# A change to a kernel

A Trainium2 kernel in Tile for eight cores. Each change is traced through the code before it is run; then its result is given, and at the end why.

## The inputs

From the reference program:

~~~python
kernel_name = 'mk_xattn_ffn_d1_seqx_r8_dc7007'
~~~

The reference program's inputs, by name, type and shape, before any split over the cores:

~~~text
x: bfloat16 [32, 64, 256]
ctx_2048: bfloat16 [32, 64, 256]
L0_xattn_Wq: bfloat16 [64, 64]
L0_xattn_bq: bfloat16 [64]
L0_xattn_Wk: bfloat16 [64, 64]
L0_xattn_bk: bfloat16 [64]
L0_xattn_Wv: bfloat16 [64, 64]
L0_xattn_bv: bfloat16 [64]
L0_xattn_Wo: bfloat16 [64, 64]
L0_xattn_bo: bfloat16 [64]
L0_ffn_w1: bfloat16 [704, 256]
L0_ffn_w2: bfloat16 [256, 704]
L0_ffn_w3: bfloat16 [704, 256]
~~~

## The kernel

This version passes the check below.

~~~python
import math
import ml_dtypes
import numpy as np
import concourse.bass as bass
import concourse.tile as tile
from concourse import mybir
F32 = mybir.dt.float32
BF16 = mybir.dt.bfloat16
F16 = mybir.dt.float16
ALU = mybir.AluOpType
ACTF = mybir.ActivationFunctionType
AX = mybir.AxisListType
NH, KC, T, C = 8, 8, 256, 64
HID = 704
HS = HID // 8
EPS = 1e-5
def input_shard_spec():
    ax = ("core_a", "core_b", "hbm")
    return {
        "x": (ax, None, None),
        "ctx_2048": (ax, None, None),
        "L0_ffn_w1": (ax, None),
        "L0_ffn_w3": (ax, None),
        "L0_ffn_w2": (None, ax),
    }
def _consts():
    inv = 1.0 / (10000.0 ** (np.arange(0, KC, 2, dtype=np.float32) / KC))
    ang = np.arange(T, dtype=np.float32)[None, :] * inv[:, None]
    cos, sin = np.cos(ang), np.sin(ang)
    r = np.arange(128) % 32
    f = r % 4
    qt = np.where((r < 16)[:, None], cos[f], sin[f])
    kt = np.where(((r // 8) % 2 == 0)[:, None], cos[f], sin[f])
    tabs = np.concatenate([qt, kt], axis=1).astype(np.float16)
    sel = np.zeros((2, 64, 256), np.float32)
    for h in range(NH):
        for rr in range(32):
            col = h * 32 + rr
            j = rr % 8
            for which in range(2):
                plain = (rr < 16) if which == 0 else ((rr // 8) % 2 == 0)
                if plain:
                    sel[which, h * 8 + j, col] = 1.0
                elif j < 4:
                    sel[which, h * 8 + j + 4, col] = -1.0
                else:
                    sel[which, h * 8 + j - 4, col] = 1.0
    pack = np.zeros((128, 1024), np.uint16)
    pack[0:64, 0:256] = sel[0].astype(ml_dtypes.bfloat16).view(np.uint16)
    pack[64:128, 0:256] = sel[1].astype(ml_dtypes.bfloat16).view(np.uint16)
    pack[:, 256:768] = tabs.view(np.uint16)
    pack[:, 768:896] = np.eye(128, dtype=np.float32).astype(ml_dtypes.bfloat16).view(np.uint16)
    pack[:, 896:1024] = np.eye(128, dtype=np.float16).view(np.uint16)
    return pack.view(ml_dtypes.bfloat16)
def kernel(tc, ins, outs):
    nc = tc.nc
    out = outs[0]
    pack_d = nc.inline_tensor(_consts(), "const_pack")
    ET = mybir.EngineType
    with (
        tc.sbuf_pool(name="cst", bufs=1) as cst,
        tc.sbuf_pool(name="wk", bufs=2) as wk,
        tc.sbuf_pool(name="pp", bufs=4) as ppool,
        tc.psum_pool(name="ps", bufs=3) as ps,
        tc.psum_pool(name="pso", bufs=1) as pso,
        tc.psum_pool(name="pss", bufs=2) as pss,
    ):
        xs = cst.tile([128, 2, T], BF16, name="xs")
        cs = cst.tile([128, 2, T], BF16, name="cs")
        pack = cst.tile([128, 1024], BF16, name="pack")
        wqk = cst.tile([128, 64], BF16, name="wqk")
        wvo = cst.tile([64, 2, 64], BF16, name="wvo")
        bqk = cst.tile([128, 1], BF16, name="bqk")
        bvo = cst.tile([128, 2], BF16, name="bvo")
        w13 = cst.tile([HS, 2, 256], BF16, name="w13")
        w2s = cst.tile([128, 2, HS], BF16, name="w2s")
        wmine = cst.tile([128, 608], BF16, name="wmine")
        wall = cst.tile([128, 8, 608], BF16, name="wall")
        wsum = cst.tile([128, 4], F32, name="wsum")
        wsums = cst.tile([128, 8, 4], F32, name="wsums")
        every = [cst.tile([128, 8, T], BF16, name=f"every{p}") for p in range(2)]
        mine = [cst.tile([128, T], BF16, name=f"mine{p}") for p in range(2)]
        cc_ctx = tc.collective(
            replica_groups=[list(range(8))],
            shared_outs=[wsums[:], wall[:], every[0][:], every[1][:]],
            sems=4,
        )
        def col(n):
            return ins[f"L0_xattn_{n}"][:].rearrange("(a b) -> a b", b=1)
        sel = pack[:, 0:256]
        tabs = pack[:, 256:768].bitcast(F16).rearrange("q (a t) -> q a t", a=2)
        idb = pack[:, 768:896]
        idh = pack[:, 896:1024].bitcast(F16)
        mhalf = cst.tile([128, 1], F32, name="mhalf")
        phalf = cst.tile([128, 1], F32, name="phalf")
        ones = cst.tile([128, 128], F32, name="ones")
        scr = cst.tile([128, 1], F32, name="scr")
        v9 = [cst.tile([128, 2, NH, 9], BF16, name=f"v9_{b}") for b in range(4)]
        woT = cst.tile([128, 128], F16, name="woT")
        poall = pso.tile([128, 2, 2, NH, 9], F32, name="poall")
        wqs = cst.tile([128, 256], F16, name="wqs")
        wks = cst.tile([128, 256], BF16, name="wks")
        wvT = cst.tile([128, 64], BF16, name="wvT")
        bias = cst.tile([128, 4], F32, name="bias")
        bo2 = cst.tile([128, 1], F32, name="bo2")
        kc = cst.tile([128, 3], F32, name="kc")
        wm = cst.tile([128, 3], F32, name="wm")
        wsc = cst.tile([128, 3], F32, name="wsc")
        xn = [cst.tile([128, T], F16, name=f"xn{p}") for p in range(2)]
        on = [cst.tile([128, 2, 128], F16, name=f"on{p}") for p in range(2)]
        S2 = (EPS / 127.0) ** 2
        def loads():
            nc.sync.dma_start(out=pack[:], in_=pack_d[:, :])
            nc.scalar.dma_start(out=wqk[64:128, :], in_=ins["L0_xattn_Wk"][:, :])
            nc.sync.dma_start(out=cs[:], in_=ins["ctx_2048"].rearrange("(p a) c t -> (a c) p t", a=2))
            nc.scalar.dma_start(out=xs[:], in_=ins["x"].rearrange("(p a) c t -> (a c) p t", a=2))
            nc.sync.dma_start(out=wqk[0:64, :], in_=ins["L0_xattn_Wq"][:, :])
            nc.sync.dma_start(out=bqk[64:128, :], in_=col("bk"))
            nc.sync.dma_start(out=bqk[0:64, :], in_=col("bq"))
            nc.sync.dma_start(out=wvo[:, 0, :], in_=ins["L0_xattn_Wv"][:, :])
            nc.sync.dma_start(out=wvo[:, 1, :], in_=ins["L0_xattn_Wo"][:, :])
            for i, n in enumerate(("bv", "bo")):
                for d in range(2):
                    nc.sync.dma_start(out=bvo[d * 64 : d * 64 + 64, i : i + 1], in_=col(n))
            nc.gpsimd.dma_start(out=w13[:, 0, :], in_=ins["L0_ffn_w1"][:, :])
            nc.gpsimd.dma_start(out=w13[:, 1, :], in_=ins["L0_ffn_w3"][:, :])
            nc.gpsimd.dma_start(out=w2s[:], in_=ins["L0_ffn_w2"].rearrange("(k q) h -> q k h", q=128))
        def fills():
            nc.vector.memset(mhalf[:], -0.5)
            nc.vector.memset(phalf[:], 0.5)
            nc.scalar.activation(out=scr[:], in_=mhalf[:], func=ACTF.Exp)
            nc.vector.memset(ones[:], 1.0)
            nc.vector.memset(wsum[:], 0.0)
            for b in range(4):
                nc.vector.memset(v9[b][:], 1.0)
            nc.vector.memset(wmine[:], 0.0)
            nc.vector.memset(woT[:], 0.0)
        def ln_stats(src, nm):
            st = wk.tile([128, 6], F32, name="st" + nm)
            mv = wk.tile([128, 2], F32, name="mv" + nm)
            nc.vector.bn_stats(out=st[:], in_=src)
            nc.vector.bn_aggr(out=mv[:], in_=st[:])
            return mv
        def ln1_a(p):
            mv = ln_stats(xs[:, p, :], "1")
            ve = wk.tile([128, 1], F32, name="ve1")
            rs = wk.tile([128, 1], F32, name="rs1")
            nc.vector.tensor_scalar(out=ve[:], in0=mv[:, 1:2], scalar1=EPS, scalar2=None, op0=ALU.add)
            nc.gpsimd.tensor_tensor(out=rs[:], in0=ve[:], in1=mhalf[:], op=ALU.pow)
            return mv, rs
        def ln1_b(p, mv, rs, eng):
            eng.tensor_scalar(out=xn[p][:], in0=xs[:, p, :], scalar1=mv[:, 0:1], scalar2=rs[:], op0=ALU.subtract, op1=ALU.mult)
        def prep_qk():
            for which, dst in ((1, wks), (0, wqs)):
                w = slice(which * 64, which * 64 + 64)
                pqk = ps.tile([128, 512], F32, name="pqk", tag="m")
                for d in range(2):
                    nc.tensor.matmul(pqk[d * 64 : d * 64 + 64, 0:256], lhsT=wqk[w, :], rhs=sel[w, :], start=True, stop=True)
                for j in range(2):
                    nc.tensor.matmul(pqk[:, 256 + j : 257 + j], lhsT=sel[w, j * 128 : j * 128 + 128], rhs=bqk[w, :], start=True, stop=True)
                nc.vector.tensor_copy(out=dst[:], in_=pqk[:, 0:256])
                nc.vector.tensor_copy(out=bias[:, which * 2 : which * 2 + 2], in_=pqk[:, 256:258])
                yield
        def prep_vo():
            pvo = ps.tile([128, 512], F32, name="pvo", tag="m")
            for d in range(2):
                nc.tensor.matmul(pvo[d * 64 : d * 64 + 64, 0:64], lhsT=wvo[:, 0, :], rhs=idb[0:64, 0:64], start=True, stop=True)
                nc.tensor.matmul(pvo[d * 64 : d * 64 + 64, 64:128], lhsT=wvo[:, 1, :], rhs=idb[0:64, 0:64], start=True, stop=True)
            nc.vector.tensor_copy(out=wvT[:], in_=pvo[:, 0:64])
            for d in range(2):
                s = slice(d * 64, d * 64 + 64)
                nc.vector.tensor_copy(out=woT[s, s], in_=pvo[s, 64:128])
        def prep_bo():
            pbo = ps.tile([128, 512], F32, name="pbo", tag="m")
            nc.tensor.matmul(pbo[:, 0:1], lhsT=woT[:], rhs=bvo[:, 0:1], start=True, stop=True)
            nc.vector.tensor_tensor(out=bo2[:], in0=pbo[:, 0:1], in1=bvo[:, 1:2], op=ALU.add)
        strips = [[[cst.tile([128, T], F16, name=f"st{b}{w}{j}") for j in range(2)] for w in range(2)] for b in range(4)]
        def rope(b, which, j):
            p, a = b // 2, b % 2
            s = slice(a * 64, a * 64 + 64)
            pj = ps.tile([128, T], F32, name="pj", tag="m")
            src = cs[s, p, :] if which else xn[p][s, :]
            nc.tensor.matmul(pj[:], lhsT=(wks if which else wqs)[s, j * 128 : j * 128 + 128], rhs=src, start=True, stop=True)
            nc.vector.scalar_tensor_tensor(
                out=strips[b][which][j][:], in0=pj[:], scalar=bias[:, which * 2 + j : which * 2 + j + 1],
                in1=tabs[:, which, :], op0=ALU.add, op1=ALU.mult,
            )
        def vproj(b):
            p, a = b // 2, b % 2
            s = slice(a * 64, a * 64 + 64)
            pv = ps.tile([128, 2, 64], F32, name="pv", tag="m")
            for st in range(2):
                nc.tensor.matmul(pv[:, st, :], lhsT=cs[s, p, st * 128 : st * 128 + 128], rhs=wvT[s, :], start=True, stop=True)
            nc.vector.tensor_copy(
                out=v9[b][:, :, :, 0:8].rearrange("q a h c -> q (a h) c"),
                in_=pv[:].rearrange("q a (h c) -> q (a h) c", c=8),
            )
        pS, pe = {}, {}
        def scores(e):
            b, hp = e // 4, e % 4
            pS[e] = pss.tile([128, 2, 2, T], F32, name="pS", tag="s")
            for st in range(2):
                for hh in range(2):
                    h = hp * 2 + hh
                    r = slice((h % 4) * 32, (h % 4) * 32 + 32)
                    nc.tensor.matmul(
                        pS[e][:, hh, st, :], lhsT=strips[b][1][h // 4][r, st * 128 : st * 128 + 128],
                        rhs=strips[b][0][h // 4][r, :], start=True, stop=True,
                        tile_position=((h % 4) * 32, 0),
                    )
        def expo(e):
            pe[e] = ppool.tile([128, 2, 2, T], BF16, name="pe")
            nc.scalar.activation(out=pe[e][:], in_=pS[e][:], func=ACTF.Exp, scale=1.0 / math.sqrt(KC))
        def pv_mm(e):
            b, hp = e // 4, e % 4
            for hh in range(2):
                h = hp * 2 + hh
                for tt in range(2):
                    for st in range(2):
                        nc.tensor.matmul(
                            poall[:, b % 2, tt, h, :], lhsT=pe[e][:, hh, st, tt * 128 : tt * 128 + 128],
                            rhs=v9[b][:, st, h, :], start=st == 0, stop=st == 1,
                        )
        def normalise(b):
            p, a = b // 2, b % 2
            po = poall[:, a]
            rd = wk.tile([128, 16], F32, name="rd")
            nc.vector.reciprocal(out=rd[:], in_=po.rearrange("q a h c -> q (a h) c")[:, :, 8])
            for tt in range(2):
                nc.vector.tensor_tensor(
                    out=on[p][:, tt, a * 64 : a * 64 + 64].rearrange("q (h c) -> q h c", c=8),
                    in0=po[:, tt, :, 0:8],
                    in1=rd[:, tt * 8 : tt * 8 + 8].unsqueeze(2).broadcast_to([128, 8, 8]), op=ALU.mult,
                )
        def ffn(p, aux):
            tail = p == 1
            pt = ps.tile([128, 2, 128], F16, name="ptO", tag="m")
            for tt in range(2):
                nc.tensor.transpose(pt[:, tt, :], on[p][:, tt, :], idh)
            oT = wk.tile([128, T], F16, name="oT")
            nc.vector.tensor_copy(out=oT[:], in_=pt[:].rearrange("q a b -> q (a b)"))
            px = ps.tile([128, T], F32, name="px", tag="m")
            nc.tensor.matmul(px[:], lhsT=woT[:], rhs=oT[:], start=True, stop=True)
            yield
            x1 = wk.tile([128, T], F32, name="x1")
            nc.vector.scalar_tensor_tensor(out=x1[:], in0=px[:], scalar=bo2[:], in1=xs[:, p, :], op0=ALU.add, op1=ALU.add)
            mv = ln_stats(x1[:], "2")
            ve = wk.tile([128, 1], F32, name="ve2")
            nc.vector.tensor_scalar(out=ve[:], in0=mv[:, 1:2], scalar1=EPS, scalar2=S2, op0=ALU.add, op1=ALU.mult)
            se = wk.tile([128, 1], F32, name="se")
            nc.gpsimd.tensor_tensor(out=se[:], in0=ve[:], in1=phalf[:], op=ALU.pow)
            xc = wk.tile([128, T], F32, name="xc")
            aux.tensor_scalar(out=xc[:], in0=x1[:], scalar1=mv[:, 0:1], scalar2=None, op0=ALU.subtract)
            yield
            am = wk.tile([128, 1], F32, name="am")
            nc.vector.tensor_reduce(out=am[:], in_=xc[:], axis=AX.X, op=ALU.max, apply_absolute_value=True)
            ac = wk.tile([128, 1], F32, name="ac")
            nc.vector.tensor_scalar(out=ac[:], in0=am[:], scalar1=1.0 / 127.0, scalar2=se[:], op0=ALU.mult, op1=ALU.max)
            ra = wk.tile([128, 1], F32, name="ra")
            nc.vector.reciprocal(out=ra[:], in_=ac[:])
            xq = wk.tile([128, T], F16, name="xq")
            aux.tensor_scalar(out=xq[:], in0=xc[:], scalar1=ra[:], scalar2=1536.0, op0=ALU.mult, op1=ALU.add)
            yield
            ptx = ps.tile([128, 2, 128], F16, name="ptx", tag="m")
            for dk in range(2):
                nc.tensor.transpose(ptx[:, dk, :], xq[:, dk * 128 : dk * 128 + 128], idh)
            rse = wk.tile([128, 1], F32, name="rse")
            nc.vector.reciprocal(out=rse[:], in_=se[:])
            isx = wk.tile([128, 1], F32, name="isx")
            nc.vector.tensor_scalar(out=isx[:], in0=ac[:], scalar1=rse[:], scalar2=EPS / 127.0, op0=ALU.mult, op1=ALU.mult)
            xqT = wk.tile([128, 2, 128], BF16, name="xqT")
            nc.vector.tensor_scalar(out=xqT[:], in0=ptx[:], scalar1=-1536.0, scalar2=None, op0=ALU.add)
            cc = wk.tile([128, 2], F32, name="cc")
            nc.vector.tensor_scalar(out=cc[:, 0:1], in0=isx[:], scalar1=kc[:, 0:1], scalar2=0.5, op0=ALU.mult, op1=ALU.mult)
            nc.vector.tensor_scalar(out=cc[:, 1:2], in0=isx[:], scalar1=isx[:], scalar2=kc[:, 1:2], op0=ALU.mult, op1=ALU.mult)
            yield
            rc = wk.tile([128, 1], F32, name="rc")
            nc.vector.reciprocal(out=rc[:], in_=cc[:, 1:2])
            ec = wk.tile([128, 1], F32, name="ec")
            nc.vector.tensor_scalar(out=ec[:], in0=rc[:], scalar1=EPS / 127.0, scalar2=None, op0=ALU.mult)
            g = wk.tile([128, HID], F32, name="g")
            mg = wk.tile([128, 2], F32, name="mg")
            if tail:
                p1t = pss.tile([128, 2, 512], F32, name="p1t", tag="s")
                p3t = pss.tile([128, 2, 512], F32, name="p3t", tag="s")
            pp = []
            for ch in range(2):
                if tail:
                    p1, p3 = p1t[:, ch, 0:352], p3t[:, ch, 0:352]
                else:
                    p1 = ps.tile([128, 352], F32, name="p1", tag="m")[:]
                    p3 = ps.tile([128, 352], F32, name="p3", tag="m")[:]
                pp.append((p1, p3))
                for dst, wo in ((p1, 0), (p3, 176)):
                    for dk in range(2):
                        nc.tensor.matmul(
                            dst, lhsT=xqT[:, dk, :],
                            rhs=wall[:, ch * 4 : ch * 4 + 4, wo + dk * 88 : wo + dk * 88 + 88],
                            start=dk == 0, stop=dk == 1,
                        )
                if not tail:
                    yield
                    yield from act(p, ch, p1, p3, cc, g, mg)
            if tail:
                for ch in range(2):
                    yield from act(p, ch, *pp[ch], cc, g, mg)
            t0 = wk.tile([128, 1], F32, name="t0")
            nc.vector.tensor_scalar(out=t0[:], in0=mg[:, 0:1], scalar1=1.0 / 127.0, scalar2=ec[:], op0=ALU.mult, op1=ALU.max)
            t1 = wk.tile([128, 1], F32, name="t1")
            nc.vector.tensor_scalar(out=t1[:], in0=mg[:, 1:2], scalar1=1.0 / 127.0, scalar2=t0[:], op0=ALU.mult, op1=ALU.max)
            rh = wk.tile([128, 1], F32, name="rh")
            nc.vector.reciprocal(out=rh[:], in_=t1[:])
            c2 = wk.tile([128, 1], F32, name="c2")
            hq = wk.tile([128, HID], F16, name="hq")
            if tail:
                nc.vector.tensor_scalar(out=hq[:, 0:352], in0=g[:, 0:352], scalar1=rh[:], scalar2=1536.0, op0=ALU.mult, op1=ALU.add)
                nc.scalar.activation(out=hq[:, 352:704], in_=g[:, 352:704], func=ACTF.Copy, scale=rh[:], bias=1536.0)
            else:
                for ch in range(2):
                    o = slice(ch * 352, ch * 352 + 352)
                    aux.tensor_scalar(out=hq[:, o], in0=g[:, o], scalar1=rh[:], scalar2=1536.0, op0=ALU.mult, op1=ALU.add)
            nc.vector.tensor_scalar(out=c2[:], in0=t1[:], scalar1=cc[:, 1:2], scalar2=kc[:, 2:3], op0=ALU.mult, op1=ALU.mult)
            yield
            hqT = wk.tile([HS, 8, 128], BF16, name="hqT")
            pths = [ps.tile([HS, 4, 128], F16, name="pth", tag="m") for _ in range(2)]
            for ch in range(2):
                for k in range(4):
                    kk = ch * 4 + k
                    nc.tensor.transpose(pths[ch][:, k, :], hq[:, kk * HS : kk * HS + HS], idh)
                if tail and ch == 1:
                    nc.scalar.activation(out=hqT[:, 4:8, :], in_=pths[1][:], func=ACTF.Copy, bias=-1536.0)
                else:
                    nc.vector.tensor_scalar(out=hqT[:, ch * 4 : ch * 4 + 4, :], in0=pths[ch][:], scalar1=-1536.0, scalar2=None, op0=ALU.add)
            yield
            py = ps.tile([128, T], F32, name="py", tag="m")
            for k in range(8):
                nc.tensor.matmul(py[:], lhsT=hqT[:, k, :], rhs=wall[0:HS, k, 352:608], start=k == 0, stop=k == 7)
            nc.vector.scalar_tensor_tensor(out=mine[p][:], in0=py[:], scalar=c2[:], in1=x1[:], op0=ALU.mult, op1=ALU.add)
            yield
        def act(p, ch, p1, p3, cc, g, mg):
            o = slice(ch * 352, ch * 352 + 352)
            th = wk.tile([128, 352], F32, name="th")
            nc.scalar.activation(out=th[:], in_=p1, func=ACTF.Tanh, scale=cc[:, 0:1])
            u = wk.tile([128, 352], F32, name="u")
            nc.vector.scalar_tensor_tensor(out=u[:], in0=th[:], scalar=1.0, in1=p1, op0=ALU.add, op1=ALU.mult)
            nc.vector.tensor_tensor(out=g[:, o], in0=u[:], in1=p3, op=ALU.mult)
            nc.vector.tensor_reduce(out=mg[:, ch : ch + 1], in_=g[:, o], axis=AX.X, op=ALU.max, apply_absolute_value=True)
            yield
        def wsum_local(cc):
            junk = wk.tile([128, 256], BF16, name="junk")
            for i in range(2):
                nc.scalar.activation(out=junk[0:HS, :], in_=w13[:, i, :], func=ACTF.Abs, accum_out=wsum[0:HS, i : i + 1])
            nc.scalar.activation(out=junk[:, 0:176], in_=w2s[:].rearrange("q a b -> q (a b)"), func=ACTF.Abs, accum_out=wsum[:, 2:3])
            inc = cc.remote_dma_broadcast_einops(wsums[:], wsum[:], remote_sem=cc.sems[0], repeat="R p f -> S p R f")
            cc.wait_inc(cc.sems[0], inc, acquire=[wsums[:]])
        def wquant(cc):
            pw = ps.tile([128, 512], F32, name="pw", tag="m")
            nc.tensor.matmul(pw[:, 0:32], lhsT=ones[:], rhs=wsums[:].rearrange("q r f -> q (r f)"), start=True, stop=True)
            wt = wk.tile([128, 3], F32, name="wt")
            nc.vector.tensor_reduce(out=wt[:], in_=pw[:, 0:32].rearrange("q (r f) -> q f r", f=4)[:, 0:3, :], axis=AX.X, op=ALU.add)
            nc.vector.tensor_scalar(out=wm[:], in0=wt[:], scalar1=1.0 / (HID * 256), scalar2=EPS, op0=ALU.mult, op1=ALU.max)
            nc.vector.reciprocal(out=wsc[:], in_=wm[:])
            yield
            for i in range(2):
                nc.gpsimd.tensor_scalar(out=w13[:, i, :], in0=w13[:, i, :], scalar1=wsc[0:HS, i : i + 1], scalar2=192.0, op0=ALU.mult, op1=ALU.add)
            f2 = w2s[:].rearrange("q a b -> q (a b)")
            nc.gpsimd.tensor_scalar(out=f2, in0=f2, scalar1=wsc[:, 2:3], scalar2=192.0, op0=ALU.mult, op1=ALU.add)
            nc.gpsimd.tensor_tensor(out=kc[:, 0:1], in0=wm[:, 0:1], in1=ones[:, 0:1], op=ALU.mult)
            nc.gpsimd.tensor_scalar(out=kc[:, 1:2], in0=wm[:, 0:1], scalar1=wm[:, 1:2], scalar2=0.5, op0=ALU.mult, op1=ALU.mult)
            nc.gpsimd.tensor_tensor(out=kc[:, 2:3], in0=wm[:, 2:3], in1=ones[:, 0:1], op=ALU.mult)
            yield
            f13 = w13[:].rearrange("q a b -> q (a b)")
            nc.vector.tensor_scalar(out=f13, in0=f13, scalar1=193.0, scalar2=191.0, op0=ALU.min, op1=ALU.max)
            nc.vector.tensor_scalar(out=f2, in0=f2, scalar1=193.0, scalar2=191.0, op0=ALU.min, op1=ALU.max)
            yield
            pt = ps.tile([128, 1024], BF16, name="ptw", tag="m")
            for i in range(2):
                for dk in range(2):
                    o = i * 176 + dk * 88
                    nc.tensor.transpose(pt[:, o : o + 88], w13[:, i, dk * 128 : dk * 128 + 128], idb[0:HS, 0:HS])
            for dk in range(2):
                nc.tensor.transpose(pt[0:HS, 352 + dk * 128 : 352 + dk * 128 + 128], w2s[:, dk, :], idb)
            nc.vector.tensor_scalar(out=wmine[:, 0:352], in0=pt[:, 0:352], scalar1=-192.0, scalar2=None, op0=ALU.add)
            nc.vector.tensor_scalar(out=wmine[0:HS, 352:608], in0=pt[0:HS, 352:608], scalar1=-192.0, scalar2=None, op0=ALU.add)
            inc = cc.remote_dma_broadcast_einops(wall[:], wmine[:], remote_sem=cc.sems[1], repeat="R p f -> S p R f")
            cc.wait_inc(cc.sems[1], inc, acquire=[wall[:]])
            yield
        def gather(cc, p):
            inc = cc.remote_dma_broadcast_einops(every[p][:], mine[p][:], remote_sem=cc.sems[2 + p], repeat="R p f -> S p R f")
            cc.wait_inc(cc.sems[2 + p], inc, acquire=[every[p][:]])
            dst = out.rearrange("(r p a) c t -> p (a c) r t", p=2, a=2)
            nc.sync.dma_start(out=dst[p], in_=every[p][:])
        with cc_ctx as cc, tc.manual_schedule(engines={ET.PE, ET.Activation, ET.DVE, ET.Pool, ET.SP}):
            loads()
            fills()
            qk = prep_qk()
            next(qk)
            st0 = ln1_a(0)
            rope(0, 1, 0)
            next(qk)
            ln1_b(0, *st0, nc.vector)
            st1 = ln1_a(1)
            ln1_b(1, *st1, nc.gpsimd)
            rope(0, 0, 0)
            scores(0)
            wsum_local(cc)
            expo(0)
            scores(1)
            expo(1)
            rope(0, 1, 1)
            rope(0, 0, 1)
            prep_vo()
            vproj(0)
            wq = wquant(cc)
            f0 = ffn(0, nc.gpsimd)
            f1 = ffn(1, nc.vector)
            side = {
                0: [lambda: rope(1, 1, 0), lambda: rope(1, 0, 0)],
                1: [],
                2: [lambda: rope(1, 1, 1), lambda: rope(1, 0, 1)],
                3: [lambda: vproj(1), lambda: next(wq)],
                4: [lambda: normalise(0), lambda: rope(2, 1, 0), lambda: rope(2, 0, 0), lambda: next(wq)],
                5: [lambda: prep_bo()],
                6: [lambda: rope(2, 1, 1), lambda: rope(2, 0, 1), lambda: next(wq)],
                7: [lambda: vproj(2), lambda: next(wq)],
                8: [lambda: normalise(1), lambda: rope(3, 1, 0), lambda: rope(3, 0, 0), lambda: next(f0)],
                9: [lambda: next(f0)],
                10: [lambda: rope(3, 1, 1), lambda: rope(3, 0, 1), lambda: next(f0)],
                11: [lambda: vproj(3), lambda: next(f0)],
                12: [lambda: normalise(2), lambda: next(f0)],
                13: [lambda: next(f0)],
                14: [lambda: next(f0)],
                15: [lambda: next(f0)],
            }
            for e in range(16):
                if e + 2 < 16:
                    scores(e + 2)
                pv_mm(e)
                if e + 2 < 16:
                    expo(e + 2)
                for f in side[e]:
                    f()
            normalise(3)
            next(f1)
            next(f0)
            next(f1)
            next(f0)
            next(f0)
            gather(cc, 0)
            for _ in f1:
                pass
            gather(cc, 1)
~~~

## The check

Each version is built for the chip and then run in the instruction-level simulator with its race detector on. The run must end, and the outputs must be finite and agree with the reference within bounds. A version can fail by a data race, a semaphore race, a deadlock, NaN or inf, wrong values, a read of memory that it has not written, or a refusal by the build. The simulator fills memory that was never written with NaN and refuses most reads of bytes that still belong to an earlier tile. Tile gives a tile its slot at its first write; tiles of one tag take their slots in the order in which the code first writes them, while other ready work may be reordered; a deadlock over slots is found when the kernel is built. The race detector takes semaphore waits and drains, with what follows from them, as order. Queue order serves between TensorE's matmuls and transposes, except in the row-tile case below; on another engine it does not order a compute instruction's write after an earlier compute instruction's read, whatever the distance. It also counts as data races, when nothing orders them, two engines on one PSUM bank and 32-partition quadrant, reads included; two matmuls from different row tiles of one tiling mode into one bank and quadrant; and two Pool instructions in which different Q7 cores both read or both write the same 16 partitions, the cores being counted from each operand's start partition. A wait on an engine's compute instruction covers its earlier compute instructions. Most reads of SBUF or PSUM bytes last written under another tensor's name are refused, padding included.

## Change 1, to the kernel above

~~~diff
--- before.py
+++ after.py
@@ -61,7 +61,8 @@
         tc.sbuf_pool(name="cst", bufs=1) as cst,
         tc.sbuf_pool(name="wk", bufs=2) as wk,
         tc.sbuf_pool(name="pp", bufs=4) as ppool,
-        tc.psum_pool(name="ps", bufs=3) as ps,
+        tc.psum_pool(name="ps", bufs=1) as ps,
+        tc.psum_pool(name="pj", bufs=1) as pjp,
         tc.psum_pool(name="pso", bufs=1) as pso,
         tc.psum_pool(name="pss", bufs=2) as pss,
     ):
@@ -95,6 +96,7 @@
         phalf = cst.tile([128, 1], F32, name="phalf")
         ones = cst.tile([128, 128], F32, name="ones")
         scr = cst.tile([128, 1], F32, name="scr")
+        wrm = cst.tile([128, 512], BF16, name="wrm")
         v9 = [cst.tile([128, 2, NH, 9], BF16, name=f"v9_{b}") for b in range(4)]
         woT = cst.tile([128, 128], F16, name="woT")
         poall = pso.tile([128, 2, 2, NH, 9], F32, name="poall")
@@ -110,11 +112,11 @@
         on = [cst.tile([128, 2, 128], F16, name=f"on{p}") for p in range(2)]
         S2 = (EPS / 127.0) ** 2
         def loads():
-            nc.sync.dma_start(out=pack[:], in_=pack_d[:, :])
-            nc.scalar.dma_start(out=wqk[64:128, :], in_=ins["L0_xattn_Wk"][:, :])
+            nc.sync.dma_start(out=xs[:], in_=ins["x"].rearrange("(p a) c t -> (a c) p t", a=2))
+            nc.scalar.dma_start(out=pack[:], in_=pack_d[:, :])
+            nc.sync.dma_start(out=wqk[0:64, :], in_=ins["L0_xattn_Wq"][:, :])
+            nc.sync.dma_start(out=wqk[64:128, :], in_=ins["L0_xattn_Wk"][:, :])
             nc.sync.dma_start(out=cs[:], in_=ins["ctx_2048"].rearrange("(p a) c t -> (a c) p t", a=2))
-            nc.scalar.dma_start(out=xs[:], in_=ins["x"].rearrange("(p a) c t -> (a c) p t", a=2))
-            nc.sync.dma_start(out=wqk[0:64, :], in_=ins["L0_xattn_Wq"][:, :])
             nc.sync.dma_start(out=bqk[64:128, :], in_=col("bk"))
             nc.sync.dma_start(out=bqk[0:64, :], in_=col("bq"))
             nc.sync.dma_start(out=wvo[:, 0, :], in_=ins["L0_xattn_Wv"][:, :])
@@ -126,6 +128,7 @@
             nc.gpsimd.dma_start(out=w13[:, 1, :], in_=ins["L0_ffn_w3"][:, :])
             nc.gpsimd.dma_start(out=w2s[:], in_=ins["L0_ffn_w2"].rearrange("(k q) h -> q k h", q=128))
         def fills():
+            nc.vector.memset(wrm[:], 0.0)
             nc.vector.memset(mhalf[:], -0.5)
             nc.vector.memset(phalf[:], 0.5)
             nc.scalar.activation(out=scr[:], in_=mhalf[:], func=ACTF.Exp)
@@ -150,17 +153,21 @@
             return mv, rs
         def ln1_b(p, mv, rs, eng):
             eng.tensor_scalar(out=xn[p][:], in0=xs[:, p, :], scalar1=mv[:, 0:1], scalar2=rs[:], op0=ALU.subtract, op1=ALU.mult)
-        def prep_qk():
-            for which, dst in ((1, wks), (0, wqs)):
-                w = slice(which * 64, which * 64 + 64)
-                pqk = ps.tile([128, 512], F32, name="pqk", tag="m")
-                for d in range(2):
-                    nc.tensor.matmul(pqk[d * 64 : d * 64 + 64, 0:256], lhsT=wqk[w, :], rhs=sel[w, :], start=True, stop=True)
-                for j in range(2):
-                    nc.tensor.matmul(pqk[:, 256 + j : 257 + j], lhsT=sel[w, j * 128 : j * 128 + 128], rhs=bqk[w, :], start=True, stop=True)
-                nc.vector.tensor_copy(out=dst[:], in_=pqk[:, 0:256])
-                nc.vector.tensor_copy(out=bias[:, which * 2 : which * 2 + 2], in_=pqk[:, 256:258])
-                yield
+        def warm(dst, n):
+            for _ in range(n):
+                nc.tensor.matmul(dst, lhsT=wrm[:, 0:128], rhs=wrm[:, 0 : dst.shape[-1]], start=True, stop=True)
+        pqk = {}
+        def prep_w(which, pool, tag):
+            w = slice(which * 64, which * 64 + 64)
+            pqk[which] = pool.tile([128, 512], F32, name="pqk", tag=tag)
+            for d in range(2):
+                nc.tensor.matmul(pqk[which][d * 64 : d * 64 + 64, 0:256], lhsT=wqk[w, :], rhs=sel[w, :], start=True, stop=True)
+            nc.scalar.activation(out=(wks if which else wqs)[:], in_=pqk[which][:, 0:256], func=ACTF.Copy)
+        def prep_b(which):
+            w = slice(which * 64, which * 64 + 64)
+            for j in range(2):
+                nc.tensor.matmul(pqk[which][:, 256 + j : 257 + j], lhsT=sel[w, j * 128 : j * 128 + 128], rhs=bqk[w, :], start=True, stop=True)
+            nc.vector.tensor_copy(out=bias[:, which * 2 : which * 2 + 2], in_=pqk[which][:, 256:258])
         def prep_vo():
             pvo = ps.tile([128, 512], F32, name="pvo", tag="m")
             for d in range(2):
@@ -174,16 +181,16 @@
             pbo = ps.tile([128, 512], F32, name="pbo", tag="m")
             nc.tensor.matmul(pbo[:, 0:1], lhsT=woT[:], rhs=bvo[:, 0:1], start=True, stop=True)
             nc.vector.tensor_tensor(out=bo2[:], in0=pbo[:, 0:1], in1=bvo[:, 1:2], op=ALU.add)
-        strips = [[[cst.tile([128, T], F16, name=f"st{b}{w}{j}") for j in range(2)] for w in range(2)] for b in range(4)]
-        def rope(b, which, j):
-            p, a = b // 2, b % 2
-            s = slice(a * 64, a * 64 + 64)
-            pj = ps.tile([128, T], F32, name="pj", tag="m")
-            src = cs[s, p, :] if which else xn[p][s, :]
-            nc.tensor.matmul(pj[:], lhsT=(wks if which else wqs)[s, j * 128 : j * 128 + 128], rhs=src, start=True, stop=True)
+        strips = [[[cst.tile([128, 2, T], F16, name=f"st{p}{w}{j}") for j in range(2)] for w in range(2)] for p in range(2)]
+        def rope(p, which, j):
+            pj = pjp.tile([128, 2, 512], F32, name="pj", tag="j")
+            for a in range(2):
+                s = slice(a * 64, a * 64 + 64)
+                src = cs[s, p, :] if which else xn[p][s, :]
+                nc.tensor.matmul(pj[:, a, 0:T], lhsT=(wks if which else wqs)[s, j * 128 : j * 128 + 128], rhs=src, start=True, stop=True)
             nc.vector.scalar_tensor_tensor(
-                out=strips[b][which][j][:], in0=pj[:], scalar=bias[:, which * 2 + j : which * 2 + j + 1],
-                in1=tabs[:, which, :], op0=ALU.add, op1=ALU.mult,
+                out=strips[p][which][j][:], in0=pj[:, :, 0:T], scalar=bias[:, which * 2 + j : which * 2 + j + 1],
+                in1=tabs[:, which, :].unsqueeze(1).broadcast_to([128, 2, T]), op0=ALU.add, op1=ALU.mult,
             )
         def vproj(b):
             p, a = b // 2, b % 2
@@ -196,16 +203,17 @@
                 in_=pv[:].rearrange("q a (h c) -> q (a h) c", c=8),
             )
         pS, pe = {}, {}
-        def scores(e):
+        def scores(e, nw=1):
             b, hp = e // 4, e % 4
             pS[e] = pss.tile([128, 2, 2, T], F32, name="pS", tag="s")
+            warm(pS[e][:, 0].rearrange("q a t -> q (a t)"), nw)
             for st in range(2):
                 for hh in range(2):
                     h = hp * 2 + hh
                     r = slice((h % 4) * 32, (h % 4) * 32 + 32)
                     nc.tensor.matmul(
-                        pS[e][:, hh, st, :], lhsT=strips[b][1][h // 4][r, st * 128 : st * 128 + 128],
-                        rhs=strips[b][0][h // 4][r, :], start=True, stop=True,
+                        pS[e][:, hh, st, :], lhsT=strips[b // 2][1][h // 4][r, b % 2, st * 128 : st * 128 + 128],
+                        rhs=strips[b // 2][0][h // 4][r, b % 2, :], start=True, stop=True,
                         tile_position=((h % 4) * 32, 0),
                     )
         def expo(e):
@@ -232,14 +240,32 @@
                     in0=po[:, tt, :, 0:8],
                     in1=rd[:, tt * 8 : tt * 8 + 8].unsqueeze(2).broadcast_to([128, 8, 8]), op=ALU.mult,
                 )
+        def absmax(dst, src, pool):
+            if pool:
+                n = src.shape[-1]
+                cur = src
+                k = 0
+                while n % 2 == 0 and n > 44:
+                    n //= 2
+                    nxt = wk.tile([128, n], F32, name=f"fold{n}")
+                    nc.gpsimd.tensor_tensor(out=nxt[:], in0=cur[:, 0:n], in1=cur[:, n : 2 * n], op=ALU.abs_max)
+                    cur = nxt[:]
+                src = cur
+            nc.vector.tensor_reduce(out=dst, in_=src, axis=AX.X, op=ALU.max, apply_absolute_value=True)
         def ffn(p, aux):
             tail = p == 1
+            tiny = nc.vector if tail else nc.gpsimd
+            if tail:
+                p13 = [pss.tile([128, 2, 512], F32, name=f"p13_{ch}", tag="s") for ch in range(2)]
+                wdst = p13[0][:, 0, :]
             pt = ps.tile([128, 2, 128], F16, name="ptO", tag="m")
             for tt in range(2):
                 nc.tensor.transpose(pt[:, tt, :], on[p][:, tt, :], idh)
             oT = wk.tile([128, T], F16, name="oT")
             nc.vector.tensor_copy(out=oT[:], in_=pt[:].rearrange("q a b -> q (a b)"))
-            px = ps.tile([128, T], F32, name="px", tag="m")
+            px = pjp.tile([128, T], F32, name="px", tag="j")
+            if tail:
+                warm(wdst, 2)
             nc.tensor.matmul(px[:], lhsT=woT[:], rhs=oT[:], start=True, stop=True)
             yield
             x1 = wk.tile([128, T], F32, name="x1")
@@ -253,7 +279,7 @@
             aux.tensor_scalar(out=xc[:], in0=x1[:], scalar1=mv[:, 0:1], scalar2=None, op0=ALU.subtract)
             yield
             am = wk.tile([128, 1], F32, name="am")
-            nc.vector.tensor_reduce(out=am[:], in_=xc[:], axis=AX.X, op=ALU.max, apply_absolute_value=True)
+            absmax(am[:], xc[:], not tail)
             ac = wk.tile([128, 1], F32, name="ac")
             nc.vector.tensor_scalar(out=ac[:], in0=am[:], scalar1=1.0 / 127.0, scalar2=se[:], op0=ALU.mult, op1=ALU.max)
             ra = wk.tile([128, 1], F32, name="ra")
@@ -262,52 +288,69 @@
             aux.tensor_scalar(out=xq[:], in0=xc[:], scalar1=ra[:], scalar2=1536.0, op0=ALU.mult, op1=ALU.add)
             yield
             ptx = ps.tile([128, 2, 128], F16, name="ptx", tag="m")
+            if tail:
+                warm(wdst, 9)
             for dk in range(2):
                 nc.tensor.transpose(ptx[:, dk, :], xq[:, dk * 128 : dk * 128 + 128], idh)
             rse = wk.tile([128, 1], F32, name="rse")
             nc.vector.reciprocal(out=rse[:], in_=se[:])
             isx = wk.tile([128, 1], F32, name="isx")
-            nc.vector.tensor_scalar(out=isx[:], in0=ac[:], scalar1=rse[:], scalar2=EPS / 127.0, op0=ALU.mult, op1=ALU.mult)
+            tiny.tensor_scalar(out=isx[:], in0=ac[:], scalar1=rse[:], scalar2=EPS / 127.0, op0=ALU.mult, op1=ALU.mult)
             xqT = wk.tile([128, 2, 128], BF16, name="xqT")
             nc.vector.tensor_scalar(out=xqT[:], in0=ptx[:], scalar1=-1536.0, scalar2=None, op0=ALU.add)
             cc = wk.tile([128, 2], F32, name="cc")
-            nc.vector.tensor_scalar(out=cc[:, 0:1], in0=isx[:], scalar1=kc[:, 0:1], scalar2=0.5, op0=ALU.mult, op1=ALU.mult)
-            nc.vector.tensor_scalar(out=cc[:, 1:2], in0=isx[:], scalar1=isx[:], scalar2=kc[:, 1:2], op0=ALU.mult, op1=ALU.mult)
-            yield
-            rc = wk.tile([128, 1], F32, name="rc")
-            nc.vector.reciprocal(out=rc[:], in_=cc[:, 1:2])
-            ec = wk.tile([128, 1], F32, name="ec")
-            nc.vector.tensor_scalar(out=ec[:], in0=rc[:], scalar1=EPS / 127.0, scalar2=None, op0=ALU.mult)
+            tiny.tensor_scalar(out=cc[:, 0:1], in0=isx[:], scalar1=kc[:, 0:1], scalar2=0.5, op0=ALU.mult, op1=ALU.mult)
+            tiny.tensor_scalar(out=cc[:, 1:2], in0=isx[:], scalar1=isx[:], scalar2=kc[:, 1:2], op0=ALU.mult, op1=ALU.mult)
+            yield
             g = wk.tile([128, HID], F32, name="g")
             mg = wk.tile([128, 2], F32, name="mg")
-            if tail:
-                p1t = pss.tile([128, 2, 512], F32, name="p1t", tag="s")
-                p3t = pss.tile([128, 2, 512], F32, name="p3t", tag="s")
-            pp = []
-            for ch in range(2):
-                if tail:
-                    p1, p3 = p1t[:, ch, 0:352], p3t[:, ch, 0:352]
-                else:
-                    p1 = ps.tile([128, 352], F32, name="p1", tag="m")[:]
-                    p3 = ps.tile([128, 352], F32, name="p3", tag="m")[:]
-                pp.append((p1, p3))
-                for dst, wo in ((p1, 0), (p3, 176)):
+            def mm1(ch, t):
+                for dst, wo in ((t[:, 0, 0:352], 0), (t[:, 1, 0:352], 176)):
                     for dk in range(2):
                         nc.tensor.matmul(
                             dst, lhsT=xqT[:, dk, :],
                             rhs=wall[:, ch * 4 : ch * 4 + 4, wo + dk * 88 : wo + dk * 88 + 88],
                             start=dk == 0, stop=dk == 1,
                         )
-                if not tail:
+            def act(ch, t):
+                o = slice(ch * 352, ch * 352 + 352)
+                th = wk.tile([128, 352], F32, name="th")
+                nc.scalar.activation(out=th[:], in_=t[:, 0, 0:352], func=ACTF.Tanh, scale=cc[:, 0:1])
+                yield
+                u = wk.tile([128, 352], F32, name="u")
+                nc.vector.scalar_tensor_tensor(out=u[:], in0=th[:], scalar=1.0, in1=t[:, 0, 0:352], op0=ALU.add, op1=ALU.mult)
+                nc.vector.tensor_tensor(out=g[:, o], in0=u[:], in1=t[:, 1, 0:352], op=ALU.mult)
+            rc = wk.tile([128, 1], F32, name="rc")
+            ec = wk.tile([128, 1], F32, name="ec")
+            if tail:
+                for ch in range(2):
+                    mm1(ch, p13[ch])
+                acts = [act(ch, p13[ch]) for ch in range(2)]
+                for a in acts:
+                    next(a)
+                nc.vector.reciprocal(out=rc[:], in_=cc[:, 1:2])
+                tiny.tensor_scalar(out=ec[:], in0=rc[:], scalar1=EPS / 127.0, scalar2=None, op0=ALU.mult)
+                for ch in range(2):
+                    for _ in acts[ch]:
+                        pass
+                    absmax(mg[:, ch : ch + 1], g[:, ch * 352 : ch * 352 + 352], False)
+            else:
+                for ch in range(2):
+                    t = pjp.tile([128, 2, 512], F32, name="p13", tag="j")
+                    mm1(ch, t)
                     yield
-                    yield from act(p, ch, p1, p3, cc, g, mg)
-            if tail:
-                for ch in range(2):
-                    yield from act(p, ch, *pp[ch], cc, g, mg)
-            t0 = wk.tile([128, 1], F32, name="t0")
-            nc.vector.tensor_scalar(out=t0[:], in0=mg[:, 0:1], scalar1=1.0 / 127.0, scalar2=ec[:], op0=ALU.mult, op1=ALU.max)
+                    for _ in act(ch, t):
+                        yield
+                nc.vector.reciprocal(out=rc[:], in_=cc[:, 1:2])
+                tiny.tensor_scalar(out=ec[:], in0=rc[:], scalar1=EPS / 127.0, scalar2=None, op0=ALU.mult)
+                absmax(mg[:, 0:1], g[:], True)
+            yield
+            t0 = ec
+            if tail:
+                t0 = wk.tile([128, 1], F32, name="t0")
+                nc.vector.tensor_scalar(out=t0[:], in0=mg[:, 1:2], scalar1=1.0 / 127.0, scalar2=ec[:], op0=ALU.mult, op1=ALU.max)
             t1 = wk.tile([128, 1], F32, name="t1")
-            nc.vector.tensor_scalar(out=t1[:], in0=mg[:, 1:2], scalar1=1.0 / 127.0, scalar2=t0[:], op0=ALU.mult, op1=ALU.max)
+            nc.vector.tensor_scalar(out=t1[:], in0=mg[:, 0:1], scalar1=1.0 / 127.0, scalar2=t0[:], op0=ALU.mult, op1=ALU.max)
             rh = wk.tile([128, 1], F32, name="rh")
             nc.vector.reciprocal(out=rh[:], in_=t1[:])
             c2 = wk.tile([128, 1], F32, name="c2")
@@ -319,32 +362,32 @@
                 for ch in range(2):
                     o = slice(ch * 352, ch * 352 + 352)
                     aux.tensor_scalar(out=hq[:, o], in0=g[:, o], scalar1=rh[:], scalar2=1536.0, op0=ALU.mult, op1=ALU.add)
-            nc.vector.tensor_scalar(out=c2[:], in0=t1[:], scalar1=cc[:, 1:2], scalar2=kc[:, 2:3], op0=ALU.mult, op1=ALU.mult)
+            tiny.tensor_scalar(out=c2[:], in0=t1[:], scalar1=cc[:, 1:2], scalar2=kc[:, 2:3], op0=ALU.mult, op1=ALU.mult)
             yield
             hqT = wk.tile([HS, 8, 128], BF16, name="hqT")
-            pths = [ps.tile([HS, 4, 128], F16, name="pth", tag="m") for _ in range(2)]
+            if tail:
+                warm(wdst, 9)
+                pths = [ps.tile([HS, 4, 128], F16, name="pth", tag="m"), pjp.tile([HS, 4, 128], F16, name="pth2", tag="j")]
+            else:
+                pth = ps.tile([HS, 8, 128], F16, name="pth", tag="m")
+                pths = [pth[:, 0:4, :], pth[:, 4:8, :]]
             for ch in range(2):
                 for k in range(4):
                     kk = ch * 4 + k
                     nc.tensor.transpose(pths[ch][:, k, :], hq[:, kk * HS : kk * HS + HS], idh)
+            for ch in range(2):
                 if tail and ch == 1:
                     nc.scalar.activation(out=hqT[:, 4:8, :], in_=pths[1][:], func=ACTF.Copy, bias=-1536.0)
                 else:
-                    nc.vector.tensor_scalar(out=hqT[:, ch * 4 : ch * 4 + 4, :], in0=pths[ch][:], scalar1=-1536.0, scalar2=None, op0=ALU.add)
-            yield
-            py = ps.tile([128, T], F32, name="py", tag="m")
+                    nc.vector.tensor_scalar(out=hqT[:, ch * 4 : ch * 4 + 4, :], in0=pths[ch][:, :, :], scalar1=-1536.0, scalar2=None, op0=ALU.add)
+            yield
+            if tail:
+                py = p13[1][:, 0, 0:T]
+            else:
+                py = pjp.tile([128, T], F32, name="py", tag="j")[:]
             for k in range(8):
-                nc.tensor.matmul(py[:], lhsT=hqT[:, k, :], rhs=wall[0:HS, k, 352:608], start=k == 0, stop=k == 7)
-            nc.vector.scalar_tensor_tensor(out=mine[p][:], in0=py[:], scalar=c2[:], in1=x1[:], op0=ALU.mult, op1=ALU.add)
-            yield
-        def act(p, ch, p1, p3, cc, g, mg):
-            o = slice(ch * 352, ch * 352 + 352)
-            th = wk.tile([128, 352], F32, name="th")
-            nc.scalar.activation(out=th[:], in_=p1, func=ACTF.Tanh, scale=cc[:, 0:1])
-            u = wk.tile([128, 352], F32, name="u")
-            nc.vector.scalar_tensor_tensor(out=u[:], in0=th[:], scalar=1.0, in1=p1, op0=ALU.add, op1=ALU.mult)
-            nc.vector.tensor_tensor(out=g[:, o], in0=u[:], in1=p3, op=ALU.mult)
-            nc.vector.tensor_reduce(out=mg[:, ch : ch + 1], in_=g[:, o], axis=AX.X, op=ALU.max, apply_absolute_value=True)
+                nc.tensor.matmul(py, lhsT=hqT[:, k, :], rhs=wall[0:HS, k, 352:608], start=k == 0, stop=k == 7)
+            nc.vector.scalar_tensor_tensor(out=mine[p][:], in0=py, scalar=c2[:], in1=x1[:], op0=ALU.mult, op1=ALU.add)
             yield
         def wsum_local(cc):
             junk = wk.tile([128, 256], BF16, name="junk")
@@ -393,44 +436,50 @@
         with cc_ctx as cc, tc.manual_schedule(engines={ET.PE, ET.Activation, ET.DVE, ET.Pool, ET.SP}):
             loads()
             fills()
-            qk = prep_qk()
-            next(qk)
+            pw0 = pss.tile([128, 2, 2, T], F32, name="pS", tag="s")
+            warm(pw0[:, 0].rearrange("q a t -> q (a t)"), 7)
             st0 = ln1_a(0)
-            rope(0, 1, 0)
-            next(qk)
+            prep_w(0, pjp, "j")
+            prep_w(1, ps, "m")
             ln1_b(0, *st0, nc.vector)
             st1 = ln1_a(1)
-            ln1_b(1, *st1, nc.gpsimd)
+            prep_b(1)
+            prep_b(0)
+            rope(0, 1, 0)
             rope(0, 0, 0)
-            scores(0)
+            scores(0, 0)
             wsum_local(cc)
             expo(0)
-            scores(1)
+            scores(1, 0)
             expo(1)
             rope(0, 1, 1)
             rope(0, 0, 1)
             prep_vo()
             vproj(0)
+            ln1_b(1, *st1, nc.gpsimd)
             wq = wquant(cc)
             f0 = ffn(0, nc.gpsimd)
             f1 = ffn(1, nc.vector)
+            R = lambda *a: (lambda: rope(*a))
+            F0 = lambda: next(f0)
+            WQ = lambda: next(wq)
             side = {
-                0: [lambda: rope(1, 1, 0), lambda: rope(1, 0, 0)],
+                0: [],
                 1: [],
-                2: [lambda: rope(1, 1, 1), lambda: rope(1, 0, 1)],
-                3: [lambda: vproj(1), lambda: next(wq)],
-                4: [lambda: normalise(0), lambda: rope(2, 1, 0), lambda: rope(2, 0, 0), lambda: next(wq)],
-                5: [lambda: prep_bo()],
-                6: [lambda: rope(2, 1, 1), lambda: rope(2, 0, 1), lambda: next(wq)],
-                7: [lambda: vproj(2), lambda: next(wq)],
-                8: [lambda: normalise(1), lambda: rope(3, 1, 0), lambda: rope(3, 0, 0), lambda: next(f0)],
-                9: [lambda: next(f0)],
-                10: [lambda: rope(3, 1, 1), lambda: rope(3, 0, 1), lambda: next(f0)],
-                11: [lambda: vproj(3), lambda: next(f0)],
-                12: [lambda: normalise(2), lambda: next(f0)],
-                13: [lambda: next(f0)],
-                14: [lambda: next(f0)],
-                15: [lambda: next(f0)],
+                2: [lambda: vproj(1), R(1, 1, 0)],
+                3: [R(1, 0, 0)],
+                4: [lambda: normalise(0), WQ, WQ],
+                5: [prep_bo, R(1, 1, 1)],
+                6: [R(1, 0, 1), WQ, WQ],
+                7: [lambda: vproj(2)],
+                8: [lambda: normalise(1), F0],
+                9: [F0],
+                10: [F0, lambda: vproj(3)],
+                11: [F0],
+                12: [lambda: normalise(2), F0],
+                13: [F0, F0],
+                14: [F0],
+                15: [F0, F0],
             }
             for e in range(16):
                 if e + 2 < 16:
@@ -444,8 +493,8 @@
             next(f1)
             next(f0)
             next(f1)
-            next(f0)
-            next(f0)
+            for _ in f0:
+                pass
             gather(cc, 0)
             for _ in f1:
                 pass
~~~

### Trace

**Step 1, the diff.**
- Pools: `ps` drops to one buffer; new pool `pjp` (tag "j", one buffer) appears.
- `wrm` [128,512] BF16 is added, with a memset.
- Loads: the order and queues of `xs`, `pack` and `wqk` change.
- `prep_qk` becomes `prep_w` (ACT copies) and `prep_b`. `warm` is new.
- `rope(p, which, j)` does both halves into `pj` [128,2,512]; `strips` becomes [128,2,T] per pair.
- `scores` gains `warm` on `pS[e][:, 0]`.
- `absmax` folds on Pool with `ALU.abs_max`. `tiny` picks Pool or DVE.
- `ffn`: `p13` in "s" (tail) or "j"; `px`, `pth2`, `py` move; yields change.
- The driver and `side` are reordered, with `pw0` in tag "s".

**Step 2, PSUM space.** `ps`: the largest tile is `ptw`, 1024×2 = 2048 B, one bank. `pjp`: 2×512×4 = 4096 B, two banks. `pso`: 2·2·8·9·4 = 1152 B, one bank. `pss`: 2 × 4096 B, four banks. 1+2+1+4 = 8, exactly all. SBUF growth is a few KiB against some 208 usable, so no sum is needed.

**Step 3, can tag "m" with one slot deadlock?** It cannot if each tile sees its last reader, in code order, before the next is written. The sequence is `pqk[1]` (last read in `prep_b(1)`), `pvo`, `pv` 0, e=2 `pv` 1, e=4 `pw` (reduced in the same step), e=5 `pbo`, e=6 `ptw` (both `wmine` reads in the same step), e=7 `pv` 2, e=8 `ptO`, e=10 `pv` 3, e=11 `ptx`. After the loop come `ptO` of f1, `pth` of f0, then `ptx` and `pth` of f1. Each is read within the step that writes it, so no two lives overlap.

**Step 4, tag "j".** `pqk[0]` is written in `prep_w(0, pjp, "j")` and last read in `prep_b(0)`, before `rope(0,1,0)`. Each rope closes itself. The yields of f0 are: 1 px, 2 xc, 3 xq, 4 cc, 5 mm1(0), 6 tanh 0, 7 u/g 0 with mm1(1), 8 tanh 1, 9 absmax, 10 hq, 11 hqT, 12 mine. `side` makes 1+1+1+1+1+2+1+2 = 10 calls. `px` is written at e=8 and read at e=9; the last rope is at e=6. `p13` 0 is written at e=12 and last read in the second call of e=13, before the second `p13` is written there. That one is last read at e=15. Then `next(f1)` writes `px`; `next(f0)` touches only `pth`; the next `next(f1)` reads `px`; only then does the drained f0 write `py`. `pth2` follows `py`. No cycle is found.

**Step 5, tag "s".** `pw0`, `pS[0]`, `pS[1]` and so on: `pS[1]` takes the slot of `pw0`, which has no reader. In the loop `scores(e+2)` reuses the slot read by `expo(e)`, already issued. `p13[0]` is first written by `warm(wdst, 2)` after `expo(15)`, and `p13[1]` by `mm1(1, ...)`, so the order holds.

**Step 6, the warm matmuls and row tiles.** For e=2, `warm` writes 512 columns of bank 0 with K=128, then the score matmul for hh=0 writes the same bank from rows 64-95 with `tile_position`. Is that across row tiles? The rule names different row tiles of one tiling mode. The warm uses the full array, which overlaps every 32-row tile and is another mode, so queue order should serve. This pair is new: no read lies between. The Trainium skill gives the collision for row tiles of one tiling mode, which this is not. `start=True` on every score overwrites the zeros, and both halves of bank 0 (st=0,1) are rewritten. Residual doubt remains about the detector's handling of mixed modes.

**Step 7, other row tiles.** `rope` a=0 uses rows 0-63 into bank 0 and a=1 rows 64-127 into bank 1 of `pj`: separate banks. `pqk[0]` and `pqk[1]` each use one row half, in separate banks. ACT reads columns 0:256 while `prep_b` writes 256:258 of that bank; tracked dependencies inside one tensor serialise these, and likewise DVE after ACT.

**Step 8, data before use.** `scores(8)` at e=6 needs `strips[1][*][0]`, written at e=2 and 3; `scores(10)` at e=8 needs j=1, written at e=5 and 6. `ln1_b(1)` precedes `R(1, 0, 0)`. `scores(4)` at e=2 uses `strips[0]`, complete before the loop, index `b % 2` = 1. `vproj(1)` at 2 precedes `pv_mm(4)`, `vproj(2)` at 7 precedes `pv_mm(8)`, `vproj(3)` at 10 precedes `pv_mm(12)`. The four `WQ` calls end at e=6; `kc` is read at e=11 and `wall` at e=12. `prep_bo` at 5 precedes `x1` at 9. `wrm` is memset before the first warm.

**Step 9, the wk tags.** With two buffers, `x1` of f0 and f1 coexist, two in all. Tail `th` 0 and 1 are both live before `u`: two slots. `ec` serves as `t0` in f0 and is read before f1 writes its own. Folds: 256 gives 128, 64, 32; 704 gives 352, 176, 88, 44, and 44 stops the loop. Each fold tile feeds only the next.

**Step 10, values.** Folding with abs_max then an absolute max equals the old maximum. `absmax(mg[:, 0:1], g[:], True)` covers both halves, and `t1` then takes `mg[:, 0:1]` against `ec`. The tail uses `mg[:, 1:2]` first, then `mg[:, 0:1]`. The rope's `tabs` broadcast over a axis of 2 matches the shape of `pj[:, :, 0:T]`.

**Step 11, legality.** Pool operands in `tiny` and the folds (`ac`, `rse`, `isx`, `cc`, `kc`, `g`, `xc`) are all SBUF and start at partition 0, so each Q7 core keeps its own partitions. `abs_max` on Pool is new; the Trainium skill does not say whether that op is allowed there. `pth` is 8×128×2 = 2048 B, one bank. The F16 transposes write runs of 128 elements from even offsets, so pairs are aligned. DVE ops take one PSUM input each.

**Step 12, tail reuse of p13.** `warm(wdst, 9)` before the transposes rewrites bank 0 of `p13[0]` after tanh and `u` read it; `py` rewrites `p13[1]` bank 0 after `u` 1. Both are tracked write-after-read edges on a live tile. `pth2` in "j" and `pth` in "m" keep the ACT and DVE reads in different banks.

**Step 13, weighing.** No certain fault appears. The residual risks are `abs_max` on Pool (build) and the mixed-mode warm before the scores (race). The riskiest new access is the single-slot "j" handover from f1's `px` to f0's `py`, closed by the `next(f1)` standing before `for _ in f0`. The forecast is a pass.

Verdict before the run: it passes the check (chance of passing: 77 in 100).

### Result

The version was refused by the build.

~~~text
AssertionError: tensor_tensor on nc.gpsimd: abs_max with in0 dt.float32, in1 dt.float32 and out dt.float32 has no Pool-engine datapath: with a floating-point out the Pool engine runs only pow, or add, subtract and mult on floating-point inputs (neuron-cc: NCC_IBIR766 "the Pool engine only supports pow/add/subtract/mult for float TensorTensor", or NCC_IXCG966 / NCC_IXCG083 when in0 is a 32- or 64-bit integer); use nc.vector.tensor_tensor
~~~

## Trying a fix

The message says that a Pool `tensor_tensor` with float32 inputs and output may only be pow, add, subtract or mult. The new helper `absmax` issues `nc.gpsimd.tensor_tensor(..., op=ALU.abs_max)` on F32 fold tiles. It does so when `pool` is true, as in f0's `absmax(am[:], xc[:], not tail)` and `absmax(mg[:, 0:1], g[:], True)`. Steps 11 and 13 left this legality open. A repair has to take the maximum on an engine that has it. No fold is needed on the Vector engine: the `tensor_reduce` that already follows accepts `xc[:]` or `g[:]` whole. So the fold branch goes, with its flag at all three calls; the other Pool float `tensor_tensor` calls use pow or mult.

~~~diff
--- before.py
+++ after.py
@@ -241,15 +241,5 @@
                     in1=rd[:, tt * 8 : tt * 8 + 8].unsqueeze(2).broadcast_to([128, 8, 8]), op=ALU.mult,
                 )
-        def absmax(dst, src, pool):
-            if pool:
-                n = src.shape[-1]
-                cur = src
-                k = 0
-                while n % 2 == 0 and n > 44:
-                    n //= 2
-                    nxt = wk.tile([128, n], F32, name=f"fold{n}")
-                    nc.gpsimd.tensor_tensor(out=nxt[:], in0=cur[:, 0:n], in1=cur[:, n : 2 * n], op=ALU.abs_max)
-                    cur = nxt[:]
-                src = cur
+        def absmax(dst, src):
             nc.vector.tensor_reduce(out=dst, in_=src, axis=AX.X, op=ALU.max, apply_absolute_value=True)
         def ffn(p, aux):
@@ -280,5 +270,5 @@
             yield
             am = wk.tile([128, 1], F32, name="am")
-            absmax(am[:], xc[:], not tail)
+            absmax(am[:], xc[:])
             ac = wk.tile([128, 1], F32, name="ac")
             nc.vector.tensor_scalar(out=ac[:], in0=am[:], scalar1=1.0 / 127.0, scalar2=se[:], op0=ALU.mult, op1=ALU.max)
@@ -334,5 +324,5 @@
                     for _ in acts[ch]:
                         pass
-                    absmax(mg[:, ch : ch + 1], g[:, ch * 352 : ch * 352 + 352], False)
+                    absmax(mg[:, ch : ch + 1], g[:, ch * 352 : ch * 352 + 352])
             else:
                 for ch in range(2):
@@ -344,5 +334,5 @@
                 nc.vector.reciprocal(out=rc[:], in_=cc[:, 1:2])
                 tiny.tensor_scalar(out=ec[:], in0=rc[:], scalar1=EPS / 127.0, scalar2=None, op0=ALU.mult)
-                absmax(mg[:, 0:1], g[:], True)
+                absmax(mg[:, 0:1], g[:])
             yield
             t0 = ec
~~~

No `abs_max` is left on Pool. The reduce over all 256 or 704 columns yields the same absolute maximum, `mg[:, 0:1]` still covers both halves of `g`, and the fold tiles vanish, so space only shrinks. No PSUM tile or yield moves. The remaining risk is a fault that the refusal hid: the full-array warm matmuls before the row-tiled scores, or a slot order in tags "j" and "m". Both were traced without a cycle, so a pass is likely. Chance of passing: 82 in 100.

The patched version passed the check.

The pass confirms that the `abs_max` folds were what the build refused and that no fault which the check reports lay behind them; the patched version was not run on a chip. The patch cures the fault for the check and adds no order. It gives up one part of the change, the Pool folds for f0, so those two maxima go back wholly to DVE. No other printed place needs mending.

## Why change 1 failed

The deciding rule is the message's: the Pool engine's `tensor_tensor` with a floating-point output has no maximum of any kind. Before the change these lines were safe because each absolute maximum was one `nc.vector.tensor_reduce` with `apply_absolute_value=True`. The tail kept that form, since its calls pass false and never enter the loop.

On a chip. The build refuses this version, so no program exists and nothing reaches a chip.

The trace in hindsight. Step 11 reached the deciding line and left open whether Pool may run `abs_max`. Step 13 kept it among the residual risks, but forecast a pass and named the tag "j" handover as the riskiest new access. The printed code gave a warning: its Pool `tensor_tensor` calls use only `ALU.pow` and `ALU.mult`, and every elementwise or reducing maximum stood on `nc.vector`. A new operation on a different engine had no printed precedent, though only the message states the rule.

Step 4 places the calls of f0 correctly, with the third at e=10, and step 3's order of the tag "m" tiles is also right; the patched version keeps both and passes. Step 6 names the wrong rows: for e=2, `hp` is 2 and `h` is 4 at `hh` = 0, so `(h % 4) * 32` is 0 and that score matmul reads rows 0-31. Rows 64-95 belong to odd `hp`, such as e=3. Its argument does not depend on which rows, since the warm matmul spans them all, and the pass bears out that the check accepts the pair. Step 10's equality of the folded and direct maxima concerns values, and the refused version never got that far.

To carry over. When a change moves elementwise work to the Pool engine, check the op together with the operand and output dtypes: for `tensor_tensor` with a floating-point output the message allows only pow, or add, subtract and mult on floating-point inputs.
